# A change to a kernel

A Trainium2 kernel in raw Bass. Each change is traced through the code before it is run; then its result is given, and at the end why.

## The inputs

From the reference program:

~~~python
kernel_name = 'mk_xattn_ffn_d2_seqx_r8_ad4d0c'
~~~

The reference program's inputs, by name, type and shape:

~~~text
x: float32 [2, 512, 128]
ctx_1024: float32 [2, 77, 128]
mask_BxS2_bk0: bool [2, 77]
L0_xattn_Wq: float32 [128, 128]
L0_xattn_Wk: float32 [128, 128]
L0_xattn_Wv: float32 [128, 128]
L0_xattn_Wo: float32 [128, 128]
L0_ffn_W1: float32 [8, 512, 128]
L0_ffn_W2: float32 [8, 128, 512]
L0_ffn_Wr: float32 [8, 128]
L1_xattn_rms_scale: float32 [128]
L1_xattn_q_w: float32 [4, 128, 32]
L1_xattn_kv_w: float32 [2, 1, 128, 32]
L1_xattn_out_w: float32 [4, 32, 128]
L1_ffn_W: float32 [128, 128]
L1_ffn_Wp: float32 [32, 128]
L1_ffn_bp: float32 [32]
L1_ffn_sim: float32 [32, 4]
L1_ffn_temp: float32 [1]
L1_ffn_Wd0: float32 [1, 128]
L1_ffn_Wu0: float32 [128, 1]
L1_ffn_Wd1: float32 [2, 128]
L1_ffn_Wu1: float32 [128, 2]
L1_ffn_Wd2: float32 [4, 128]
L1_ffn_Wu2: float32 [128, 4]
L1_ffn_Wd3: float32 [8, 128]
L1_ffn_Wu3: float32 [128, 8]
~~~

## The kernel

This version passes the check below. Parts that the changes do not touch are left out, as marked.

~~~python
import concourse.bass as bass
from concourse import mybir
from contextlib import ExitStack
P = 128
B, S, D = 2, 512, 128
NT = S // P
TILES = B * NT
NQ, TQ = 4, 2
SQ = TQ * P
KC = 77
KCP = 80
H0, HD0 = 16, 8
GH = 4
G0 = H0 // GH
VS = GH * HD0
NB, BK = 3, 103
KB = (0, 103, 205)
H1, HD1 = 4, 32
E, F = 8, 512
FC = F // P
E1 = 4
RANKS = [1, 2, 4, 8]
RMAX = max(RANKS)
RSUM = E1 * RMAX
PROJ = 32
LAG = 4
NH = 6
NST = 4
NY = 3
PAIRS = FC // 2
UQ = E * PAIRS
UNITS = NQ * UQ
NEVER = -(2.0 ** 100)
CLAMP = 4.605170185988091
EULER = 2.718281828459045
def columns(*widths):
    out, at = {}, 0
    for name, n in widths:
        out[name] = slice(at, at + n)
        at += n
    return out, at
C0, C0W = columns(("ident", P), ("block", GH * KC), ("ones", GH * KC), ("vmask", NB * VS))
W0, W0W = columns(("k", G0 * 96), ("q", G0 * 96), ("v", D), ("o", D))
C1, C1W = columns(("rope", 2 * S), ("kcos", KC), ("ksin", KC), ("block", H1 * KC),
                  ("tie8", E), ("tie4", E1))
W1, W1W = columns(("r", E), ("q", D), ("qrot", D), ("k", D), ("krot", D), ("v", HD1), ("o", D), ("rms", 1),
                  ("pd", PROJ + RSUM), ("base", D), ("up", D), ("bp", PROJ), ("sim", E1 * PROJ), ("temp", 1))
def fused_layers(nc, x, ctx_nat, ctx_t, ctx_4, mask, c0, w0, c1, w1, up_w, down_w, out):
    fp32 = mybir.dt.float32
    f32r = mybir.dt.float32r
    u8 = mybir.dt.uint8
    ALU = mybir.AluOpType
    ACT = mybir.ActivationFunctionType
    AX = mybir.AxisListType
    UH = NB * 2
    with ExitStack() as ctx:
        def sb(name, shape, dt=fp32):
            return ctx.enter_context(nc.sbuf_tensor(name, shape, dt))
        def sem(name):
            return ctx.enter_context(nc.semaphore(name))
        def sems(name, n=B):
            return [sem(f"{name}{k}") for k in range(n)]
        PS = ctx.enter_context(nc.psum_tensor("PS", [P, 8, 512], fp32))
# ... lines 64 to 67 left out
        X = sb("X", [P, TILES, D])
        Z = sb("Z", [P, TILES, D])
        stats = sb("stats", [P, TILES, 6]); mv = sb("mv", [P, TILES, 2])
        rstd = sb("rstd", [P, TILES]); ve = sb("ve", [P, TILES]); mhalf = sb("mhalf", [P, TILES]); one = sb("one", [P, 1])
        ZT = sb("ZT", [P, B * S])
# ... lines 73 to 86 left out
        pick = sb("pick", [P, 2, TILES, E]); gw = sb("gw", [P, 2, TILES]); gate = sb("gate", [P, TILES, E])
        ctxn = sb("ctxn", [KC, B, D]); cstat = sb("cstat", [KC, B]); crms = sb("crms", [KC, B]); mn = sb("mn", [KC, B, D])
        mnT = sb("mnT", [P, B, KC]); Kr = sb("Kr", [P, 2, B, KC]); Kb = sb("Kb", [P, B, H1, KC])
        Kbhi = sb("Kbhi", [P, B, H1 * KC], f32r); Kblo = sb("Kblo", [P, B, H1 * KC], f32r)
        V1 = sb("V1", [KC, B, HD1])
        maskw = sb("maskw", [1, B * KCP // 4], mybir.dt.uint32); keep = sb("keep", [1, B, KC])
        fill = sb("fill", [1, B, H1 * KC], f32r); onesf = sb("onesf", [1, P]); onesr = sb("onesr", [1, P], f32r)
        mx1 = sb("mx1", [P, TILES, H1])
        Q1hi, Q1lo = Zhi, Zlo
        Qr = sb("Qr", [P, 2, SQ]); Pn1 = sb("Pn1", [P, TQ, H1 * KC]); sq = sb("sq", [P, TQ, E1, PROJ])
        flat = PTs[:, :, :, :].rearrange("p u j n -> p (u j n)")
        PT1 = flat[0:KC, 0:H1 * SQ].rearrange("p (h n) -> p h n", h=H1)
        OnT1, rs1, gdT = flat[:, 4 * SQ:5 * SQ], flat[:, 5 * SQ:6 * SQ], flat[0:RSUM, 6 * SQ:7 * SQ]
        pj = sb("pj", [P, TILES, PROJ]); dn = sb("dn", [P, TILES, RSUM])
        ss = sb("ss", [P, TILES]); rn = sb("rn", [P, TILES]); lg = sb("lg", [P, TILES, E1]); mx = sb("mx", [P, TILES])
        ex = sb("ex", [P, TILES, E1]); lw = sb("lw", [P, TILES]); eq = sb("eq", [P, TILES, E1])
        simq = sb("simq", [P, E1, PROJ]); euler = sb("euler", [P, TQ, E1])
        simn = sb("simn", [P, E1, PROJ]); sims = sb("sims", [P, E1]); tscale = sb("tscale", [P, 1])
        ld_x = sems("ld_x"); ld_id = sem("ld_id"); ld_ctx = sem("ld_ctx"); ld_ctx4 = sem("ld_ctx4"); ld_wk = sem("ld_wk"); ld_wq = sem("ld_wq"); ld_wvo = sem("ld_wvo")
        ld_c0 = sem("ld_c0"); ld_c1 = sem("ld_c1"); ld_w1 = sem("ld_w1"); ld_ctxn = sem("ld_ctxn")
        ld_mask = sem("ld_mask"); ld_up = sems("ld_up", NST); ld_down = sem("ld_down")
        dve_step = sem("dve_step"); pool_step = sem("pool_step")
        stats0_ok = sems("stats0_ok"); rstd0_ok = sems("rstd0_ok"); z0_ok = sems("z0_ok"); zt0_ps = sems("zt0_ps"); zt0_ok = sems("zt0_ok")
        stats_ok = sems("stats_ok", NQ); rstd_ok = sems("rstd_ok", NQ); z_ok = sems("z_ok", NQ); zt_ps = sems("zt_ps", NQ); zt_ok = sems("zt_ok", NQ); x_ok = sems("x_ok", NQ)
        warm_ok = sem("warm_ok"); consts = sem("consts"); idr_ok = sem("idr_ok"); kones = sem("kones")
        k_ps = sem("k_ps"); k_hi = sem("k_hi"); k2_ok = sem("k2_ok"); k_ok = sems("k_ok"); v_ps = sem("v_ps"); v_ok = sem("v_ok")
        q_ps = sems("q_ps"); q_hi = sems("q_hi"); q_raw = sem("q_raw"); q_ok = sems("q_ok")
# ... lines 114 to 116 left out
        w_hi = sem("w_hi"); w_up = sem("w_up"); z_hi = sems("z_hi", NQ); zsplit_ok = sems("zsplit_ok", NQ)
        lg_ps = sem("lg_ps"); lg_read = sem("lg_read"); margin = sem("margin"); gw_ok = sem("gw_ok")
        h_ps = sem("h_ps"); silu_ok = sem("silu_ok"); down_ok = sem("down_ok"); y_used = sem("y_used")
        c_ss = sem("c_ss"); c_rms = sem("c_rms"); mn_ok = sem("mn_ok"); mn_ps = sem("mn_ps"); mnt_ok = sem("mnt_ok")
        kv1_ps = sem("kv1_ps"); kv1_read = sem("kv1_read"); kb_ok = sem("kb_ok"); k1_ok = sem("k1_ok"); w1s_ok = sem("w1s_ok"); fill_ok = sem("fill_ok")
        q1_ps = sem("q1_ps"); q1_rot = sem("q1_rot"); q1_hi = sem("q1_hi"); q1_ok = sem("q1_ok")
        nat1_ps = sem("nat1_ps"); sub1_ok = sem("sub1_ok"); exp1_ok = sem("exp1_ok")
        tr1_ps = sem("tr1_ps"); pt1_ok = sem("pt1_ok"); pv1_ok = sem("pv1_ok")
        ont1_ok = sem("ont1_ok"); proj1_ps = sem("proj1_ps")
        sim_ss = sem("sim_ss"); sim_rn = sem("sim_rn"); t_min = sem("t_min"); t_exp = sem("t_exp")
        pd_ps = sem("pd_ps"); pss_ok = sem("pss_ok"); prn_ok = sem("prn_ok"); d_ok = sem("d_ok"); ex_ok = sem("ex_ok")
        gd_ok = sem("gd_ok"); gd_ps = sem("gd_ps"); gdt_ok = sem("gdt_ok"); f_ps = sem("f_ps")
        stored = sem("stored")
        x_d = x.rearrange("b (t p) d -> p (b t) d", p=P)
        out_d = out.rearrange("b (t p) d -> p (b t) d", p=P)
        QBANK = ((1, 2, 3, 4), (1, 2, 3, 1))
        TURN1 = (4, 5, 6, 7)
        OUT0 = (5, 5, 6, 7)
        TURN2 = (6, 6, 6, 0)
        QK = (7, 7, 7, 1)
        NAT1 = ((6, 7), (6, 7), (6, 7), (2, 3))
        PV1 = (6, 6, 6, 0)
        OUT1 = (7, 7, 7, 1)
        TURN3 = (5, 5, 5, 2)
        PD = (5, 5, 5, 3)
        GD = (5, 5, 5, 6)
        LAST = (5, 5, 5, 4)
        ROUTES = (slice(0, 2), slice(2, 4), slice(4, 8))
        def quarter(q):
            return slice(q * TQ, (q + 1) * TQ)
        def columns_of(q):
            return slice(q * SQ, (q + 1) * SQ)
        def tiles(b):
            return slice(b * NT, (b + 1) * NT)
        def tokens(b):
            return slice(b * S, (b + 1) * S)
        block = ctx.enter_context(nc.Block())
        @block.sync
        def _(sp):
            def part(cols):
                return w0[:, cols]
            sp.dma_start(X[:, tiles(0), :], x_d[:, tiles(0), :]).then_inc(ld_x[0], 16)
            sp.dma_start(W0s[:, W0["q"]], part(W0["q"])).then_inc(ld_wq, 16)
            sp.dma_start(X[:, tiles(1), :], x_d[:, tiles(1), :]).then_inc(ld_x[1], 16)
            sp.dma_start(ctx4[:, :, :], ctx_4).then_inc(ld_ctx4, 16)
            sp.dma_start(W0s[:, W0["v"].start:W0["o"].stop], part(slice(W0["v"].start, W0["o"].stop))).then_inc(ld_wvo, 16)
            sp.dma_start(C1s[:, :], c1).then_inc(ld_c1, 16)
            sp.dma_start(W1s[:, :], w1).then_inc(ld_w1, 16)
            sp.dma_start(ctxn[:, :, :], ctx_nat).then_inc(ld_ctxn, 16)
            sp.dma_start(maskw[:, :], mask).then_inc(ld_mask, 16)
            for e in range(NST):
                sp.dma_start(Wst[:, e, :], up_w[e]).then_inc(ld_up[e], 16)
            for half in range(2):
                es = slice(half * E // 2, (half + 1) * E // 2)
                sp.dma_start(W2s[:, es, :, :], down_w[:, es, :, :]).then_inc(ld_down, 16)
            for e in range(NST, E):
                sp.wait_ge(w_up, e - NST + 1)
                sp.dma_start(Wst[:, e - NST, :], up_w[e]).then_inc(ld_up[e - NST], 16)
            for q in range(NQ):
                sp.wait_ge(x_ok[q], 3)
                sp.dma_start(out_d[:, quarter(q), :], X[:, quarter(q), :]).then_inc(stored, 16)
            sp.wait_ge(stored, 16 * NQ)
        @block.gpsimd
        def _(pool):
            def link(ins, count=[0]):
                count[0] += 1
                ins.then_inc(pool_step, 1)
                pool.wait_ge(pool_step, count[0])
            def inverse_root_first(b):
                pool.wait_ge(stats0_ok[b], 1)
                nc.gpsimd.tensor_tensor(rstd[:, tiles(b)], ve[:, tiles(b)], mhalf[:, tiles(b)], ALU.pow).then_inc(rstd0_ok[b], 1)
                pool.wait_ge(rstd0_ok[b], 1)
            def inverse_root(layer, q):
                pool.wait_ge(stats_ok[q], layer)
                nc.gpsimd.tensor_tensor(rstd[:, quarter(q)], ve[:, quarter(q)], mhalf[:, quarter(q)], ALU.pow).then_inc(rstd_ok[q], 1)
                pool.wait_ge(rstd_ok[q], layer)
            def split_weights(e):
                k = e % NST
                pool.wait_ge(ld_up[k], 16 * (e // NST + 1))
                nc.gpsimd.tensor_tensor(W1hi[:, e, :], Wst[:, k, :], one[:, :].broadcast_to([P, F]), ALU.mult).then_inc(w_hi, 1)
                pool.wait_ge(w_hi, e + 1)
                nc.gpsimd.tensor_tensor(W1lo[:, e, :], Wst[:, k, :], W1hi[:, e, :].bitcast(fp32), ALU.subtract).then_inc(w_up, 1)
                pool.wait_ge(w_up, e + 1)
            def proj_norms(q):
                pool.wait_ge(pss_ok, q + 1)
                nc.gpsimd.tensor_tensor(rn[:, quarter(q)], ss[:, quarter(q)], mhalf[:, quarter(q)], ALU.pow).then_inc(prn_ok, 1)
                pool.wait_ge(prn_ok, q + 1)
            def low_rank_power(q):
                pool.wait_ge(d_ok, q + 1)
                nc.gpsimd.tensor_tensor(ex[:, quarter(q), :], euler[:, :, :], ex[:, quarter(q), :], ALU.pow).then_inc(ex_ok, 1)
                pool.wait_ge(ex_ok, q + 1)
# ... lines 208 to 269 left out
        def _(act):
# ... lines 271 to 274 left out
            def copy(to, source):
                return nc.scalar.activation(to, source, ACT.Copy)
            def zt_first(b):
                act.wait_ge(zt0_ps[b], 1)
                copy(ZT[:, tokens(b)], PS[:, 0, :]).then_inc(zt0_ok[b], 1)
            def q_high(b, g):
                act.wait_ge(q_ps[b], g + 1)
                copy(Qaug[0:96, b, g, :], PS[0:96, QBANK[b][g], :]).then_inc(q_hi[b], 1)
                if b:
                    copy(H[32:64, g, :], PS[32:64, QBANK[b][g], :]).then_inc(q_raw, 1)
            def k_high(n):
                act.wait_ge(k_ps, n + 1)
                copy(K2[:, 2 * n:2 * n + 2, :, :].rearrange("p g b k -> p (g b k)"), PS[0:96, 6 + n, 0:2 * B * KC]).then_inc(k_hi, 1)
            def m_rows(b):
                act.wait_ge(m_ps, b + 1)
                for g in (0, 2):
                    copy(Qaug[96:P, b, g, :], PS[32 * g:32 * g + 32, 4, :]).then_inc(m_even, 1)
# ... lines 292 to 299 left out
            def z_split(q):
                act.wait_ge(zt_ps[q], 1)
                copy(Zhi[:, columns_of(q)], PS[:, TURN1[q], 0:SQ]).then_inc(z_hi[q], 1)
                copy(ZT[:, columns_of(q)], PS[:, TURN1[q], 0:SQ]).then_inc(zt_ok[q], 1)
            def key_ones(b):
                act.wait_ge(ld_c0, 16)
                copy(Kaug[96:P, b, :, :], C0s[96:P, C0["ones"]].unsqueeze(1).broadcast_to([32, G0, GH * KC])).then_inc(kones, 1)
# ... lines 307 to 326 left out
            def hidden(u):
                act.wait_ge(h_ps, u + 1)
                if u >= NH:
                    act.wait_ge(down_ok, u - NH + 1)
                nc.scalar.activation(H[:, u % NH, :], PS[:, u % 2, :], ACT.Silu).then_inc(silu_ok, 1)
            def half_tanh(n):
                act.wait_ge(margin, n + 1)
                nc.scalar.activation(gw[:, 0, ROUTES[n]], gw[:, 0, ROUTES[n]], ACT.Tanh, scale=0.5).then_inc(gw_ok, 1)
            def zt_copy(layer, q):
                act.wait_ge(zt_ps[q], layer)
                copy(ZT[:, columns_of(q)], PS[:, (TURN2, TURN3)[layer - 2][q], 0:SQ]).then_inc(zt_ok[q], 1)
            def q1_high(q):
                act.wait_ge(q1_rot, q + 1)
                copy(Q1hi[:, columns_of(q)], Qr[:, 0, :]).then_inc(q1_hi, 1)
            def exp1(q, t, n):
                act.wait_ge(sub1_ok, TQ * q + t + n)
                nc.scalar.activation(Pn1[:, t:t + n, :], Pn1[:, t:t + n, :], ACT.Exp, scale=float(HD1) ** -0.5).then_inc(exp1_ok, n)
            def turned_copy(q, t):
                act.wait_ge(tr1_ps, TQ * q + t + 1)
                if q:
                    act.wait_ge(pv1_ok, q)
                copy(PT1[:, :, t * P:(t + 1) * P], PS[0:KC, NAT1[q][t], :].rearrange("p (h n) -> p h n", h=H1)).then_inc(pt1_ok, 1)
            def low_rank_exp(q):
                act.wait_ge(d_ok, q + 1)
                nc.scalar.activation(ex[:, quarter(q), :], ex[:, quarter(q), :], ACT.Exp).then_inc(ex_ok, 1)
            def gated_down_copy(q):
                act.wait_ge(gd_ps, q + 1)
                copy(gdT, PS[0:RSUM, GD[q], 0:SQ]).then_inc(gdt_ok, 1)
            for u in range(UNITS):
                hidden(u)
# ... lines 357 to 391 left out
            turned_copy(2, 0)
            turned_copy(2, 1)
            zt_copy(2, 3)
            q1_high(3)
            exp1(3, 0, 1)
            exp1(3, 1, 1)
            zt_copy(3, 2)
            turned_copy(3, 0)
            turned_copy(3, 1)
            low_rank_exp(2)
            zt_copy(3, 3)
            gated_down_copy(2)
            low_rank_exp(3)
            gated_down_copy(3)
        @block.vector
        def _(dve):
            def link(ins, count=[0]):
                count[0] += 1
                ins.then_inc(dve_step, 1)
                dve.wait_ge(dve_step, count[0])
            def moments(span, layer, done):
# ... lines 413 to 419 left out
                a, c = (1.0 + e2, e1 * e2) if layer == 2 else (1.0, e1)
                nc.vector.tensor_scalar(ve[:, span], mv[:, span, 1], a, c, ALU.mult, ALU.add).then_inc(done, 1)
            def scaled(span, done):
                for t in range(span.start, span.stop):
                    last = nc.vector.tensor_scalar(Z[:, t, :], X[:, t, :], mv[:, t, 0:1], rstd[:, t:t + 1],
                                                   ALU.subtract, ALU.mult)
                last.then_inc(done, 1)
            def stats_first(b):
                dve.wait_ge(ld_x[b], 16)
                moments(tiles(b), 0, stats0_ok[b])
            def apply_first(b):
                dve.wait_ge(rstd0_ok[b], 1)
                scaled(tiles(b), z0_ok[b])
            def norm_stats(layer, q):
                if layer == 2:
                    dve.wait_ge(y_used, E * (q + 1))
                else:
                    dve.wait_ge(x_ok[q], 1 + layer // 3)
                moments(quarter(q), layer, stats_ok[q])
            def norm_apply(layer, q):
                dve.wait_ge(rstd_ok[q], layer)
                scaled(quarter(q), z_ok[q])
            def add_to_x(q, bank, at):
                nc.vector.tensor_tensor(X[:, quarter(q), :], PS[:, bank, at:at + SQ].rearrange("p (t d) -> p t d", d=D),
                                        X[:, quarter(q), :], ALU.add).then_inc(x_ok[q], 1)
            def k_low(n):
                dve.wait_ge(k_hi, n + 1)
                lo = K2[64:96, 2 * n:2 * n + 2, :, :].rearrange("p g b k -> p (g b k)")
                nc.vector.tensor_tensor(lo, PS[64:96, 6 + n, 0:2 * B * KC], lo.bitcast(fp32), ALU.subtract).then_inc(k2_ok, 1)
            def k_spread():
                dve.wait_ge(k2_ok, 2)
                dve.wait_ge(ld_c0, 16)
                nc.vector.tensor_tensor(Kaug[0:96, 0, :, :].rearrange("p g (i k) -> p g i k", i=GH), K2[:, :, 0, :].bitcast(fp32).unsqueeze(2).broadcast_to([96, G0, GH, KC]),
                                        C0s[0:96, C0["block"]].rearrange("p (i k) -> p i k", i=GH).unsqueeze(1).broadcast_to([96, G0, GH, KC]), ALU.mult).then_inc(k_ok[0], 1)
            def v_blocks(b):
                dve.wait_ge(v_ps, b + 1)
                nc.vector.tensor_tensor(V2[:, b, :, :, :], PS[0:BK, (0, 6)[b], 0:NB * D].rearrange("p (j g v) -> p j g v", j=NB, g=G0),
                                        C0s[0:BK, C0["vmask"]].rearrange("p (j v) -> p j v", j=NB).unsqueeze(2).broadcast_to([BK, NB, G0, VS]), ALU.mult).then_inc(v_ok, 1)
            def q_low(g):
                dve.wait_ge(q_hi[0], g + 1)
                lo = Qaug[32:64, 0, g, :]
                nc.vector.tensor_tensor(lo, PS[32:64, QBANK[0][g], :], lo.bitcast(fp32), ALU.subtract).then_inc(q_ok[0], 1)
            def nat_first(n):
                t, gp = n // 2, n % 2
# ... lines 464 to 468 left out
            def nat_second(n):
                dve.wait_ge(nat_ps, 8 + n + 1)
                nc.vector.tensor_reduce(negm[:, 1, n // G0, n % G0, :], PS[:, 4 + n % 2, 0:GH * KC].rearrange("p (i k) -> p i k", i=GH),
                                        AX.X, ALU.max, negate=True).then_inc(nat_max, 1)
# ... lines 473 to 478 left out
            def m_rows_odd(b):
                dve.wait_ge(m_ps, b + 1)
                for g in (1, 3):
                    nc.vector.tensor_copy(Qaug[96:P, b, g, :], PS[32 * g:32 * g + 32, 4, :]).then_inc(m_odd, 1)
# ... lines 483 to 489 left out
            def z_low(q):
                dve.wait_ge(z_hi[q], 1)
                dve.wait_ge(zt_ok[q], 1)
                nc.vector.tensor_tensor(Zlo[:, columns_of(q)], ZT[:, columns_of(q)], Zhi[:, columns_of(q)].bitcast(fp32),
                                        ALU.subtract).then_inc(zsplit_ok[q], 1)
            def first_residual(q):
                dve.wait_ge(proj_ps, q + 1)
                add_to_x(q, OUT0[q], (q == 1) * SQ)
            def context_norms():
                dve.wait_ge(ld_ctxn, 16)
                link(nc.vector.tensor_tensor(mn[:, :, :], ctxn[:, :, :], ctxn[:, :, :], ALU.mult))
                link(nc.vector.reduce_sum(cstat[:, :], mn[:, :, :], AX.X))
                nc.vector.tensor_scalar(cstat[:, :], cstat[:, :], 1.0 / D, 1e-6, ALU.mult, ALU.add).then_inc(c_ss, 1)
            def temperature():
                dve.wait_ge(ld_w1, 16)
                nc.vector.tensor_scalar_min(tscale[:, :], W1s[:, W1["temp"]], CLAMP).then_inc(t_min, 1)
            def weights_second():
                dve.wait_ge(ld_w1, 16)
                sim = W1s[:, W1["sim"]].rearrange("p (e n) -> p e n", e=E1)
                link(nc.vector.tensor_tensor(simq[:, :, :], sim, sim, ALU.mult))
                link(nc.vector.reduce_sum(sims[:, :], simq[:, :, :], AX.X))
                nc.vector.tensor_scalar_max(sims[:, :], sims[:, :], 1e-24).then_inc(sim_ss, 1)
                link(nc.vector.tensor_scalar_add(W1s[:, W1["rms"]], W1s[:, W1["rms"]], 1.0))
                weights = W1s[:, W1["q"].start:W1["v"].stop]
                nc.vector.tensor_scalar(weights, weights, W1s[:, W1["rms"]], None, ALU.mult).then_inc(w1s_ok, 1)
            def mask_rows():
                dve.wait_ge(ld_mask, 16)
# ... lines 517 to 519 left out
                nc.vector.tensor_scalar(fill[:, :, :].rearrange("p b (i k) -> p b i k", i=H1), keep[:, :, :].unsqueeze(2).broadcast_to([1, B, H1, KC]),
                                        -1.0, -NEVER, ALU.add, ALU.mult).then_inc(fill_ok, 1)
            def context_rows():
                dve.wait_ge(c_rms, 1)
# ... lines 524 to 531 left out
                    last = nc.vector.tensor_tensor(Kr[:, n, :, :], PS[:, 5, n * B * KC:(n + 1) * B * KC].rearrange("p (b k) -> p b k", b=B),
                                                   C1s[:, C1[table]].unsqueeze(1).broadcast_to([P, B, KC]), ALU.mult)
                last.then_inc(kv1_read, 1)
            def directions():
                dve.wait_ge(sim_rn, 1)
                dve.wait_ge(t_exp, 1)
                link(nc.vector.tensor_scalar(sims[:, :], sims[:, :], tscale[:, :], None, ALU.mult))
                link(nc.vector.tensor_tensor(simn[:, :, :], W1s[:, W1["sim"]].rearrange("p (e n) -> p e n", e=E1),
                                             sims[:, :].unsqueeze(2).broadcast_to([P, E1, PROJ]), ALU.mult))
            nc.vector.memset(warm[:, :].bitcast(fp32), 0.0).then_inc(warm_ok, 1)
            stats_first(0)
            apply_first(0)
            k_low(0)
            k_low(1)
            k_spread()
            stats_first(1)
            q_low(0)
            q_low(1)
            apply_first(1)
# ... lines 551 to 575 left out
            def logits_copy(n):
                dve.wait_ge(lg_ps, n + 1)
                ts = ROUTES[n]
                nc.vector.tensor_copy(Lg[:, ts, :], PS[:, 5, 0:(ts.stop - ts.start) * E].rearrange("p (t e) -> p t e", e=E)).then_inc(lg_read, 1)
                dve.wait_ge(lg_read, n + 1)
            def choose(n, rank):
                ts = ROUTES[n]
                nt = ts.stop - ts.start
                def bc(ap):
                    return ap.unsqueeze(2).broadcast_to([P, nt, E])
                row, tied = Lg[:, ts, :], tie[:, ts, :]
                if rank == 1:
                    link(nc.vector.scalar_tensor_tensor(row, pick[:, 0, ts, :], -3.0e38, row, ALU.mult, ALU.add))
                link(nc.vector.tensor_reduce(top[:, rank, ts], row, AX.X, ALU.max))
                if rank == 1:
                    nc.vector.tensor_tensor(gw[:, 0, ts], top[:, 0, ts], top[:, 1, ts], ALU.subtract).then_inc(margin, 1)
                link(nc.vector.tensor_tensor(tied, row, bc(top[:, rank, ts]), ALU.is_equal))
                link(nc.vector.tensor_tensor(tied, tied, C1s[:, C1["tie8"]].unsqueeze(1).broadcast_to([P, nt, E]), ALU.mult))
                link(nc.vector.tensor_reduce(tiem[:, ts], tied, AX.X, ALU.max))
                link(nc.vector.tensor_tensor(pick[:, rank, ts, :], tied, bc(tiem[:, ts]), ALU.is_equal))
            def weigh(n):
                ts = ROUTES[n]
                def bc(ap):
                    return ap.unsqueeze(2).broadcast_to([P, ts.stop - ts.start, E])
# ... lines 600 to 605 left out
                link(nc.vector.tensor_tensor(g, g, tie[:, ts, :], ALU.add))
            def gated(n):
                q, e = n // E, n % E
                dve.wait_ge(down_ok, PAIRS * (n + 1))
                if n:
                    dve.wait_ge(y_used, n)
                for k in range(TQ):
                    t = q * TQ + k
                    last = nc.vector.scalar_tensor_tensor(X[:, t, :], PS[:, 2 + n % NY, k * P:(k + 1) * P], gate[:, t, e:e + 1], X[:, t, :],
                                                          ALU.mult, ALU.add)
                last.then_inc(y_used, 1)
            def rotate(q):
                dve.wait_ge(q1_ps, q + 1)
                at = q % 2 * S
                link(nc.vector.tensor_tensor(Qr[:, :, :].rearrange("p n s -> p (n s)"), PS[:, QK[q], :], C1s[:, C1["rope"].start + at:C1["rope"].start + at + S], ALU.mult))
                nc.vector.tensor_tensor(Qr[:, 0, :], Qr[:, 0, :], Qr[:, 1, :], ALU.add).then_inc(q1_rot, 1)
            def q1_low(q):
                dve.wait_ge(q1_hi, q + 1)
                nc.vector.tensor_tensor(Q1lo[:, columns_of(q)], Qr[:, 0, :], Q1hi[:, columns_of(q)].bitcast(fp32), ALU.subtract).then_inc(q1_ok, 1)
            def subtract_max(q, t):
                dve.wait_ge(nat1_ps, TQ * q + t + 1)
                if q:
                    dve.wait_ge(tr1_ps, TQ * q)
                got = PS[:, NAT1[q][t], 0:H1 * KC].rearrange("p (i k) -> p i k", i=H1)
                most = mx1[:, TQ * q + t, :]
                link(nc.vector.tensor_reduce(most, got, AX.X, ALU.max))
                nc.vector.tensor_tensor(Pn1[:, t, :].rearrange("p (i k) -> p i k", i=H1), got,
                                        most.unsqueeze(2).broadcast_to([P, H1, KC]), ALU.subtract).then_inc(sub1_ok, 1)
            def normalise1(q):
                dve.wait_ge(pv1_ok, q + 1)
                if q:
                    dve.wait_ge(proj1_ps, q)
                link(nc.vector.reciprocal(rs1, PS[:, PV1[q], SQ:2 * SQ]))
                nc.vector.tensor_tensor(OnT1, PS[:, PV1[q], 0:SQ], rs1, ALU.mult).then_inc(ont1_ok, 1)
            def residual1(q):
                dve.wait_ge(proj1_ps, q + 1)
                add_to_x(q, OUT1[q], 0)
            def bc4(ap):
                return ap.unsqueeze(2).broadcast_to([P, TQ, E1])
            def project(q):
                dve.wait_ge(pd_ps, q + 1)
                ts = quarter(q)
                got = PS[:, PD[q], SQ:SQ + TQ * (PROJ + RSUM)].rearrange("p (t c) -> p t c", t=TQ)
                link(nc.vector.tensor_tensor(pj[:, ts, :], got[:, :, 0:PROJ], W1s[:, W1["bp"]].unsqueeze(1).broadcast_to([P, TQ, PROJ]), ALU.add))
                link(nc.vector.tensor_tensor(sq[:, :, 0, :], pj[:, ts, :], pj[:, ts, :], ALU.mult))
                link(nc.vector.reduce_sum(ss[:, ts], sq[:, :, 0, :], AX.X))
                nc.vector.tensor_scalar_max(ss[:, ts], ss[:, ts], 1e-24).then_inc(pss_ok, 1)
                nc.vector.tensor_copy(dn[:, ts, :], got[:, :, PROJ:PROJ + RSUM])
            def match(q):
                ts = quarter(q)
                link(nc.vector.tensor_tensor(sq[:, :, :, :], pj[:, ts, :].unsqueeze(2).broadcast_to([P, TQ, E1, PROJ]),
                                             simn[:, :, :].unsqueeze(1).broadcast_to([P, TQ, E1, PROJ]), ALU.mult))
                link(nc.vector.reduce_sum(lg[:, ts, :], sq[:, :, :, :], AX.X))
            def margins(q):
                ts = quarter(q)
                dve.wait_ge(prn_ok, q + 1)
                link(nc.vector.tensor_tensor(lg[:, ts, :], lg[:, ts, :], bc4(rn[:, ts]), ALU.mult))
                link(nc.vector.reduce_max(mx[:, ts], lg[:, ts, :], AX.X))
                nc.vector.tensor_tensor(ex[:, ts, :], lg[:, ts, :], bc4(mx[:, ts]), ALU.subtract).then_inc(d_ok, 1)
            def choose_one(q):
                ts = quarter(q)
                link(nc.vector.tensor_tensor(eq[:, ts, :], lg[:, ts, :], bc4(mx[:, ts]), ALU.is_equal))
                link(nc.vector.tensor_tensor(eq[:, ts, :], eq[:, ts, :], C1s[:, C1["tie4"]].unsqueeze(1).broadcast_to([P, TQ, E1]), ALU.mult))
                link(nc.vector.reduce_max(mx[:, ts], eq[:, ts, :], AX.X))
                link(nc.vector.tensor_tensor(eq[:, ts, :], eq[:, ts, :], bc4(mx[:, ts]), ALU.is_equal))
                dve.wait_ge(ex_ok, q + 1)
                link(nc.vector.reduce_sum(lw[:, ts], ex[:, ts, :], AX.X))
                link(nc.vector.reciprocal(lw[:, ts], lw[:, ts]))
                link(nc.vector.tensor_tensor(eq[:, ts, :], eq[:, ts, :], bc4(lw[:, ts]), ALU.mult))
                parts = dn[:, ts, :].rearrange("p t (e r) -> p t e r", e=E1)
                nc.vector.tensor_tensor(parts, parts, eq[:, ts, :].unsqueeze(3).broadcast_to([P, TQ, E1, RMAX]), ALU.mult).then_inc(gd_ok, 1)
            def finish(q):
                dve.wait_ge(f_ps, q + 1)
                add_to_x(q, LAST[q], 0)
            norm_apply(1, 1)
            logits_copy(0)
            choose(0, 0)
            choose(0, 1)
            normalise(2)
            weigh(0)
            gated(0)
            weights_second()
            normalise(3)
# ... lines 689 to 730 left out
            for m in range(2, NQ):
                p, r = m - 1, m - 2
                gated(E * m - 1)
                norm_stats(2, p)
                residual1(r)
                norm_apply(2, p)
                norm_stats(3, r)
                gated(E * m)
                norm_apply(3, r)
                rotate(p)
                gated(E * m + 1)
                q1_low(p)
                project(r)
                gated(E * m + 2)
                subtract_max(p, 0)
                subtract_max(p, 1)
                gated(E * m + 3)
                match(r)
                margins(r)
                gated(E * m + 4)
                choose_one(r)
                gated(E * m + 5)
                gated(E * m + 6)
                finish(r)
                if p < 2:
                    normalise1(p)
            gated(E * NQ - 1)
            norm_stats(2, 3)
            norm_apply(2, 3)
            normalise1(2)
            rotate(3)
            residual1(2)
            q1_low(3)
            norm_stats(3, 2)
            subtract_max(3, 0)
            subtract_max(3, 1)
            norm_apply(3, 2)
            project(2)
            normalise1(3)
            match(2)
            residual1(3)
            norm_stats(3, 3)
            margins(2)
            norm_apply(3, 3)
            choose_one(2)
            project(3)
            match(3)
            margins(3)
            choose_one(3)
            finish(2)
            finish(3)
        @block.tensor
        def _(pe):
            def transposes_first(b):
                pe.wait_ge(z0_ok[b], 1)
                for t in range(NT):
                    last = nc.tensor.transpose(PS[:, 0, t * P:(t + 1) * P], Z[:, b * NT + t, :], ident)
                last.then_inc(zt0_ps[b], 1)
            def transposes(layer, q):
                pe.wait_ge(z_ok[q], layer)
                bank = (TURN1, TURN2, TURN3)[layer - 1][q]
                if layer == 1 and q == 1:
                    pe.wait_ge(lg_read, 1)
                if layer == 1 and q == 0:
                    pe.wait_ge(m_even, 4)
                    pe.wait_ge(m_odd, 4)
                if layer == 2 and 1 <= q < 3:
                    pe.wait_ge(ont1_ok, q)
                if layer == 3 and 1 <= q < 3:
                    pe.wait_ge(x_ok[q - 1], 3)
                for t in range(TQ):
                    last = nc.tensor.transpose(PS[:, bank, t * P:(t + 1) * P], Z[:, q * TQ + t, :], ident)
                last.then_inc(zt_ps[q], 1)
            def idle_turns(n, bank):
                for _ in range(n):
                    nc.tensor.matmul(PS[:, bank, :], warm[:, 0:P], warm[:, :], start=True, stop=True)
            def q_proj(b, g):
# ... lines 808 to 812 left out
                nc.tensor.matmul(PS[0:96, QBANK[b][g], :], W0s[:, W0["q"]][:, 96 * g:96 * g + 96],
                                 ZT[:, tokens(b)], start=True, stop=True).then_inc(q_ps[b], 1)
            def nat_first(n):
                t, gp = n // 2, n % 2
# ... lines 817 to 886 left out
            def values(b, j):
                weighted_values(b, j)
                sums(b, j)
# ... lines 890 to 1023 left out
            def q1_proj(q):
                pe.wait_ge(zt_ok[q], 2)
                pe.wait_ge(w1s_ok, 1)
                if 1 <= q < 3:
                    pe.wait_ge(x_ok[q - 1], 2)
                for n, name in enumerate(("q", "qrot")):
                    last = nc.tensor.matmul(PS[:, QK[q], n * SQ:(n + 1) * SQ], W1s[:, W1[name]], ZT[:, columns_of(q)], start=True, stop=True)
                last.then_inc(q1_ps, 1)
            def nat1(q):
# ... lines 1033 to 1036 left out
                for t in range(TQ):
# ... lines 1038 to 1041 left out
                    nc.tensor.matmul(to, Q1lo[:, at], Kbhi[:, b, :], start=False, stop=False)
                    nc.tensor.matmul(to, onesr[:, :], fill[:, b, :], start=False, stop=True).then_inc(nat1_ps, 1)
            def turn(q, t):
                pe.wait_ge(exp1_ok, TQ * q + t + 1)
# ... lines 1046 to 1048 left out
            def values1(q):
                pe.wait_ge(pt1_ok, TQ * (q + 1))
                for column in range(2):
                    for h in range(H1):
                        last = nc.tensor.matmul(PS[HD1 * h:HD1 * (h + 1), PV1[q], column * SQ:(column + 1) * SQ], (V1[:, q // 2, :], ones1[:, :])[column], PT1[:, h, :],
                                                start=True, stop=True)
                last.then_inc(pv1_ok, 1)
            def out1_proj(q):
                pe.wait_ge(ont1_ok, q + 1)
                for t in range(TQ):
                    last = nc.tensor.matmul(PS[:, OUT1[q], t * P:(t + 1) * P], OnT1[:, t * P:(t + 1) * P], W1s[:, W1["o"]], start=True, stop=True)
                last.then_inc(proj1_ps, 1)
            def projections(q):
                pe.wait_ge(zt_ok[q], 3)
                w = PROJ + RSUM
                for t in range(TQ):
                    last = nc.tensor.matmul(PS[:, PD[q], SQ + t * w:SQ + (t + 1) * w], ZT[:, q * SQ + t * P:q * SQ + (t + 1) * P], W1s[:, W1["pd"]], start=True, stop=True)
                last.then_inc(pd_ps, 1)
            def gated_down_rows(q):
                pe.wait_ge(gd_ok, q + 1)
                for t in range(TQ):
                    last = nc.tensor.transpose(PS[0:RSUM, GD[q], t * P:(t + 1) * P], dn[:, q * TQ + t, :], ident)
                last.then_inc(gd_ps, 1)
            def base_product(q):
                for t in range(TQ):
                    nc.tensor.matmul(PS[:, LAST[q], t * P:(t + 1) * P], ZT[:, q * SQ + t * P:q * SQ + (t + 1) * P], W1s[:, W1["base"]], start=(t == 0), stop=False)
            def last_product(q):
                pe.wait_ge(gdt_ok, q + 1)
                if q < NQ - 1:
                    base_product(q)
                for t in range(TQ):
                    last = nc.tensor.matmul(PS[:, LAST[q], t * P:(t + 1) * P], gdT[:, t * P:(t + 1) * P], W1s[0:RSUM, W1["up"]], start=False, stop=(t == TQ - 1))
                last.then_inc(f_ps, 1)
            def keep_clock(n, bank=4):
                for _ in range(n):
                    nc.tensor.matmul(PS[:, bank, :], identr[:, :], W1hi[:, 0, :], start=True, stop=True)
            up(0)
            up(1)
            values(1, 2)
            router(0)
            up(2)
# ... lines 1090 to 1140 left out
            values1(2)
            pe.wait_ge(y_used, NQ * E - 2)
            keep_clock(8)
            transposes(2, 3)
# ... lines 1145 to 1148 left out
            nat1(3)
            keep_clock(4)
            turn(3, 0)
            transposes(3, 2)
            turn(3, 1)
            projections(2)
            values1(3)
            keep_clock(10)
            out1_proj(3)
            keep_clock(10)
            transposes(3, 3)
            keep_clock(2)
            projections(3)
            base_product(3)
            gated_down_rows(2)
            keep_clock(2, 1)
            last_product(2)
            keep_clock(6, 1)
            gated_down_rows(3)
            last_product(3)
def kernel(**inputs):
    import numpy as np
    import concourse.bacc as bacc
    from concourse.bass_utils import run_bass_kernel_spmd as run
    a = {k: np.asarray(v) for k, v in inputs.items()}
    f4 = np.float32
    def pack(cols, width, **parts):
        out = np.zeros((P, width), f4)
        for name, (row, part) in parts.items():
            out[row:row + part.shape[0], cols[name]] = part
        return out
    row = np.arange(P)
    def block_mask(rows, per, heads):
        m = np.zeros((rows, heads, KC), f4)
        m[np.arange(rows), (np.arange(rows) // per) % heads, :] = 1
        return m.reshape(rows, -1)
# ... lines 1185 to 1197 left out
    def rope(pos):
        rad = pos.astype(f4)[None, :] / timescale[:, None]
        sin, cos = np.sin(rad), np.cos(rad)
        return np.tile(np.concatenate([cos, cos]), (H1, 1)), np.tile(np.concatenate([-sin, sin]), (H1, 1))
# ... lines 1202 to 1204 left out
    c1 = pack(C1, C1W, rope=(0, rope_q), kcos=(0, kcos), ksin=(0, ksin), block=(0, block_mask(P, HD1, H1)),
              tie8=(0, np.tile(np.arange(E, 0, -1, dtype=f4), (P, 1))), tie4=(0, np.tile(np.arange(E1, 0, -1, dtype=f4), (P, 1))))
    def thrice(w):
        w = w.T.reshape(D, G0, 1, GH * HD0)
        return np.broadcast_to(w, (D, G0, 3, GH * HD0)).reshape(D, -1)
# ... lines 1210 to 1212 left out
    swap = np.r_[half:HD1, 0:half]
    kw = a["L1_xattn_kv_w"][0, 0]
    downs, ups = np.zeros((D, RSUM), f4), np.zeros((RSUM, D), f4)
    for i, r in enumerate(RANKS):
        downs[:, i * RMAX:i * RMAX + r] = a[f"L1_ffn_Wd{i}"].T
        ups[i * RMAX:i * RMAX + r] = a[f"L1_ffn_Wu{i}"].T
    w1 = pack(W1, W1W, r=(0, a["L0_ffn_Wr"].T), q=(0, qw.reshape(D, -1)), qrot=(0, qw[:, :, swap].reshape(D, -1)),
              k=(0, np.tile(kw, (1, H1))), krot=(0, np.tile(kw[:, swap], (1, H1))), v=(0, a["L1_xattn_kv_w"][1, 0]),
              o=(0, a["L1_xattn_out_w"].reshape(D, D)), rms=(0, a["L1_xattn_rms_scale"][:, None]),
              pd=(0, np.concatenate([a["L1_ffn_Wp"].T, downs], 1)), base=(0, a["L1_ffn_W"].T), up=(0, ups),
              bp=(0, np.tile(a["L1_ffn_bp"], (P, 1))), sim=(0, np.tile(a["L1_ffn_sim"].T.reshape(1, -1), (P, 1))),
              temp=(0, np.tile(a["L1_ffn_temp"], (P, 1))))
    up = a["L0_ffn_W1"].transpose(0, 2, 1)
    down = a["L0_ffn_W2"].reshape(E, D, FC, P).transpose(3, 0, 2, 1)
    mask = np.zeros((B, KCP), np.bool_)
    mask[:, :KC] = a["mask_BxS2_bk0"]
    arrays = {
        "x": a["x"], "ctx_nat": a["ctx_1024"].transpose(1, 0, 2), "ctx_t": a["ctx_1024"].transpose(2, 0, 1).reshape(D, B * KC),
        "ctx_4": np.tile(a["ctx_1024"].transpose(2, 0, 1), (1, 1, GH)),
# ... lines 1232 to 1236 left out
    args = [nc.dram_tensor(n, v.shape, mybir.dt.from_np(v.dtype), kind="ExternalInput").ap() for n, v in arrays.items()]
    args.append(nc.dram_tensor("out", (B, S, D), mybir.dt.float32, kind="ExternalOutput").ap())
# ... lines 1239 to 1241 left out
~~~

## The check

Each version is built for the chip and then run in the instruction-level simulator with its race detector on. The run must end, and the outputs must be finite and agree with the reference within bounds. A version can fail by a data race, a semaphore race, a deadlock, NaN or inf, wrong values, a read of memory that it has not written, or a refusal by the build. The simulator fills memory that was never written with NaN and refuses most reads of bytes that still belong to an earlier tile.

## Change 1, to the kernel above

~~~diff
--- before.py
+++ after.py
@@ -44,7 +44,7 @@
 C1, C1W = columns(("rope", 2 * S), ("kcos", KC), ("ksin", KC), ("block", H1 * KC),
                   ("tie8", E), ("tie4", E1))
 W1, W1W = columns(("r", E), ("q", D), ("qrot", D), ("k", D), ("krot", D), ("v", HD1), ("o", D), ("rms", 1),
-                  ("pd", PROJ + RSUM), ("base", D), ("up", D), ("bp", PROJ), ("sim", E1 * PROJ), ("temp", 1))
+                  ("pd", PROJ + RSUM + E1), ("base", D), ("up", D), ("bp", PROJ), ("sim", E1 * PROJ), ("temp", 1))
 def fused_layers(nc, x, ctx_nat, ctx_t, ctx_4, mask, c0, w0, c1, w1, up_w, down_w, out):
     fp32 = mybir.dt.float32
     f32r = mybir.dt.float32r
@@ -93,7 +93,7 @@
         fill = sb("fill", [1, B, H1 * KC], f32r); onesf = sb("onesf", [1, P]); onesr = sb("onesr", [1, P], f32r)
         mx1 = sb("mx1", [P, TILES, H1])
         Q1hi, Q1lo = Zhi, Zlo
-        Qr = sb("Qr", [P, 2, SQ]); Pn1 = sb("Pn1", [P, TQ, H1 * KC]); sq = sb("sq", [P, TQ, E1, PROJ])
+        Qr = sb("Qr", [P, 2, SQ]); Pn1 = sb("Pn1", [P, TQ, H1 * KC]); sq = sb("sq", [P, TQ, PROJ])
         flat = PTs[:, :, :, :].rearrange("p u j n -> p (u j n)")
         PT1 = flat[0:KC, 0:H1 * SQ].rearrange("p (h n) -> p h n", h=H1)
         OnT1, rs1, gdT = flat[:, 4 * SQ:5 * SQ], flat[:, 5 * SQ:6 * SQ], flat[0:RSUM, 6 * SQ:7 * SQ]
@@ -101,7 +101,7 @@
         ss = sb("ss", [P, TILES]); rn = sb("rn", [P, TILES]); lg = sb("lg", [P, TILES, E1]); mx = sb("mx", [P, TILES])
         ex = sb("ex", [P, TILES, E1]); lw = sb("lw", [P, TILES]); eq = sb("eq", [P, TILES, E1])
         simq = sb("simq", [P, E1, PROJ]); euler = sb("euler", [P, TQ, E1])
-        simn = sb("simn", [P, E1, PROJ]); sims = sb("sims", [P, E1]); tscale = sb("tscale", [P, 1])
+        simn = sb("simn", [P, E1, PROJ]); sims = sb("sims", [P, E1]); offset = sb("offset", [P, E1]); tscale = sb("tscale", [P, 1])
         ld_x = sems("ld_x"); ld_id = sem("ld_id"); ld_ctx = sem("ld_ctx"); ld_ctx4 = sem("ld_ctx4"); ld_wk = sem("ld_wk"); ld_wq = sem("ld_wq"); ld_wvo = sem("ld_wvo")
         ld_c0 = sem("ld_c0"); ld_c1 = sem("ld_c1"); ld_w1 = sem("ld_w1"); ld_ctxn = sem("ld_ctxn")
         ld_mask = sem("ld_mask"); ld_up = sems("ld_up", NST); ld_down = sem("ld_down")
@@ -123,7 +123,7 @@
         nat1_ps = sem("nat1_ps"); sub1_ok = sem("sub1_ok"); exp1_ok = sem("exp1_ok")
         tr1_ps = sem("tr1_ps"); pt1_ok = sem("pt1_ok"); pv1_ok = sem("pv1_ok")
         ont1_ok = sem("ont1_ok"); proj1_ps = sem("proj1_ps")
-        sim_ss = sem("sim_ss"); sim_rn = sem("sim_rn"); t_min = sem("t_min"); t_exp = sem("t_exp")
+        sim_ss = sem("sim_ss"); sim_rn = sem("sim_rn"); g_ok = sem("g_ok"); base_ps = sem("base_ps"); t_min = sem("t_min"); t_exp = sem("t_exp")
         pd_ps = sem("pd_ps"); pss_ok = sem("pss_ok"); prn_ok = sem("prn_ok"); d_ok = sem("d_ok"); ex_ok = sem("ex_ok")
         gd_ok = sem("gd_ok"); gd_ps = sem("gd_ps"); gdt_ok = sem("gdt_ok"); f_ps = sem("f_ps")
         stored = sem("stored")
@@ -141,6 +141,7 @@
         PD = (5, 5, 5, 3)
         GD = (5, 5, 5, 6)
         LAST = (5, 5, 5, 4)
+        UP = (5, 5, 5, 7)
         ROUTES = (slice(0, 2), slice(2, 4), slice(4, 8))
         def quarter(q):
             return slice(q * TQ, (q + 1) * TQ)
@@ -398,9 +399,9 @@
             zt_copy(3, 2)
             turned_copy(3, 0)
             turned_copy(3, 1)
+            gated_down_copy(2)
             low_rank_exp(2)
             zt_copy(3, 3)
-            gated_down_copy(2)
             low_rank_exp(3)
             gated_down_copy(3)
         @block.vector
@@ -538,6 +539,11 @@
                 link(nc.vector.tensor_scalar(sims[:, :], sims[:, :], tscale[:, :], None, ALU.mult))
                 link(nc.vector.tensor_tensor(simn[:, :, :], W1s[:, W1["sim"]].rearrange("p (e n) -> p e n", e=E1),
                                              sims[:, :].unsqueeze(2).broadcast_to([P, E1, PROJ]), ALU.mult))
+                start = W1["pd"].start
+                link(nc.vector.tensor_tensor(simq[:, :, :], W1s[:, start:start + PROJ].unsqueeze(1).broadcast_to([P, E1, PROJ]), simn[:, :, :], ALU.mult))
+                link(nc.vector.reduce_sum(W1s[:, W1["pd"].stop - E1:W1["pd"].stop], simq[:, :, :], AX.X))
+                link(nc.vector.tensor_tensor(simq[:, :, :], W1s[:, W1["bp"]].unsqueeze(1).broadcast_to([P, E1, PROJ]), simn[:, :, :], ALU.mult))
+                nc.vector.reduce_sum(offset[:, :], simq[:, :, :], AX.X).then_inc(g_ok, 1)
             nc.vector.memset(warm[:, :].bitcast(fp32), 0.0).then_inc(warm_ok, 1)
             stats_first(0)
             apply_first(0)
@@ -642,41 +648,52 @@
                 add_to_x(q, OUT1[q], 0)
             def bc4(ap):
                 return ap.unsqueeze(2).broadcast_to([P, TQ, E1])
-            def project(q):
+            def projected(q):
+                return PS[:, PD[q], SQ:SQ + TQ * (PROJ + RSUM + E1)].rearrange("p (t c) -> p t c", t=TQ)
+            def lengths(q):
                 dve.wait_ge(pd_ps, q + 1)
                 ts = quarter(q)
-                got = PS[:, PD[q], SQ:SQ + TQ * (PROJ + RSUM)].rearrange("p (t c) -> p t c", t=TQ)
-                link(nc.vector.tensor_tensor(pj[:, ts, :], got[:, :, 0:PROJ], W1s[:, W1["bp"]].unsqueeze(1).broadcast_to([P, TQ, PROJ]), ALU.add))
-                link(nc.vector.tensor_tensor(sq[:, :, 0, :], pj[:, ts, :], pj[:, ts, :], ALU.mult))
-                link(nc.vector.reduce_sum(ss[:, ts], sq[:, :, 0, :], AX.X))
+                link(nc.vector.tensor_tensor(pj[:, ts, :], projected(q)[:, :, 0:PROJ], W1s[:, W1["bp"]].unsqueeze(1).broadcast_to([P, TQ, PROJ]), ALU.add))
+                link(nc.vector.tensor_tensor(sq[:, :, :], pj[:, ts, :], pj[:, ts, :], ALU.mult))
+                link(nc.vector.reduce_sum(ss[:, ts], sq[:, :, :], AX.X))
                 nc.vector.tensor_scalar_max(ss[:, ts], ss[:, ts], 1e-24).then_inc(pss_ok, 1)
-                nc.vector.tensor_copy(dn[:, ts, :], got[:, :, PROJ:PROJ + RSUM])
-            def match(q):
-                ts = quarter(q)
-                link(nc.vector.tensor_tensor(sq[:, :, :, :], pj[:, ts, :].unsqueeze(2).broadcast_to([P, TQ, E1, PROJ]),
-                                             simn[:, :, :].unsqueeze(1).broadcast_to([P, TQ, E1, PROJ]), ALU.mult))
-                link(nc.vector.reduce_sum(lg[:, ts, :], sq[:, :, :, :], AX.X))
-            def margins(q):
-                ts = quarter(q)
-                dve.wait_ge(prn_ok, q + 1)
-                link(nc.vector.tensor_tensor(lg[:, ts, :], lg[:, ts, :], bc4(rn[:, ts]), ALU.mult))
-                link(nc.vector.reduce_max(mx[:, ts], lg[:, ts, :], AX.X))
-                nc.vector.tensor_tensor(ex[:, ts, :], lg[:, ts, :], bc4(mx[:, ts]), ALU.subtract).then_inc(d_ok, 1)
             def choose_one(q):
                 ts = quarter(q)
+                dve.wait_ge(g_ok, 1)
+                link(nc.vector.tensor_tensor(lg[:, ts, :], projected(q)[:, :, PROJ + RSUM:], offset[:, :].unsqueeze(1).broadcast_to([P, TQ, E1]), ALU.add))
+                link(nc.vector.reduce_max(mx[:, ts], lg[:, ts, :], AX.X))
+                nc.vector.tensor_tensor(ex[:, ts, :], lg[:, ts, :], bc4(mx[:, ts]), ALU.subtract)
                 link(nc.vector.tensor_tensor(eq[:, ts, :], lg[:, ts, :], bc4(mx[:, ts]), ALU.is_equal))
                 link(nc.vector.tensor_tensor(eq[:, ts, :], eq[:, ts, :], C1s[:, C1["tie4"]].unsqueeze(1).broadcast_to([P, TQ, E1]), ALU.mult))
                 link(nc.vector.reduce_max(mx[:, ts], eq[:, ts, :], AX.X))
                 link(nc.vector.tensor_tensor(eq[:, ts, :], eq[:, ts, :], bc4(mx[:, ts]), ALU.is_equal))
+                nc.vector.tensor_tensor(dn[:, ts, :].rearrange("p t (e r) -> p t e r", e=E1),
+                                        projected(q)[:, :, PROJ:PROJ + RSUM].rearrange("p t (e r) -> p t e r", e=E1),
+                                        eq[:, ts, :].unsqueeze(3).broadcast_to([P, TQ, E1, RMAX]), ALU.mult).then_inc(gd_ok, 1)
+            def margins(q):
+                ts = quarter(q)
+                dve.wait_ge(gd_ok, q + 1)
+                dve.wait_ge(prn_ok, q + 1)
+                nc.vector.tensor_tensor(ex[:, ts, :], ex[:, ts, :], bc4(rn[:, ts]), ALU.mult).then_inc(d_ok, 1)
+            def weights_one(q):
+                ts = quarter(q)
                 dve.wait_ge(ex_ok, q + 1)
                 link(nc.vector.reduce_sum(lw[:, ts], ex[:, ts, :], AX.X))
                 link(nc.vector.reciprocal(lw[:, ts], lw[:, ts]))
-                link(nc.vector.tensor_tensor(eq[:, ts, :], eq[:, ts, :], bc4(lw[:, ts]), ALU.mult))
-                parts = dn[:, ts, :].rearrange("p t (e r) -> p t e r", e=E1)
-                nc.vector.tensor_tensor(parts, parts, eq[:, ts, :].unsqueeze(3).broadcast_to([P, TQ, E1, RMAX]), ALU.mult).then_inc(gd_ok, 1)
+            def base_residual(q):
+                dve.wait_ge(base_ps, q + 1)
+                if q < NQ - 1:
+                    dve.wait_ge(f_ps, q + 1)
+                at = SQ * (q < NQ - 1)
+                link(nc.vector.tensor_tensor(X[:, quarter(q), :], PS[:, LAST[q], at:at + SQ].rearrange("p (t d) -> p t d", d=D),
+                                             X[:, quarter(q), :], ALU.add))
             def finish(q):
                 dve.wait_ge(f_ps, q + 1)
-                add_to_x(q, LAST[q], 0)
+                for k in range(TQ):
+                    t = q * TQ + k
+                    last = nc.vector.scalar_tensor_tensor(X[:, t, :], PS[:, UP[q], k * P:(k + 1) * P], lw[:, t:t + 1], X[:, t, :],
+                                                          ALU.mult, ALU.add)
+                last.then_inc(x_ok[q], 1)
             norm_apply(1, 1)
             logits_copy(0)
             choose(0, 0)
@@ -740,17 +757,18 @@
                 rotate(p)
                 gated(E * m + 1)
                 q1_low(p)
-                project(r)
+                lengths(r)
                 gated(E * m + 2)
                 subtract_max(p, 0)
                 subtract_max(p, 1)
                 gated(E * m + 3)
-                match(r)
+                choose_one(r)
+                gated(E * m + 4)
                 margins(r)
-                gated(E * m + 4)
-                choose_one(r)
                 gated(E * m + 5)
+                weights_one(r)
                 gated(E * m + 6)
+                base_residual(r)
                 finish(r)
                 if p < 2:
                     normalise1(p)
@@ -765,19 +783,21 @@
             subtract_max(3, 0)
             subtract_max(3, 1)
             norm_apply(3, 2)
-            project(2)
+            lengths(2)
             normalise1(3)
-            match(2)
+            choose_one(2)
             residual1(3)
             norm_stats(3, 3)
             margins(2)
             norm_apply(3, 3)
-            choose_one(2)
-            project(3)
-            match(3)
+            weights_one(2)
+            base_residual(2)
+            finish(2)
+            lengths(3)
+            choose_one(3)
             margins(3)
-            choose_one(3)
-            finish(2)
+            base_residual(3)
+            weights_one(3)
             finish(3)
         @block.tensor
         def _(pe):
@@ -1060,7 +1080,8 @@
                 last.then_inc(proj1_ps, 1)
             def projections(q):
                 pe.wait_ge(zt_ok[q], 3)
-                w = PROJ + RSUM
+                pe.wait_ge(g_ok, 1)
+                w = PROJ + RSUM + E1
                 for t in range(TQ):
                     last = nc.tensor.matmul(PS[:, PD[q], SQ + t * w:SQ + (t + 1) * w], ZT[:, q * SQ + t * P:q * SQ + (t + 1) * P], W1s[:, W1["pd"]], start=True, stop=True)
                 last.then_inc(pd_ps, 1)
@@ -1070,14 +1091,16 @@
                     last = nc.tensor.transpose(PS[0:RSUM, GD[q], t * P:(t + 1) * P], dn[:, q * TQ + t, :], ident)
                 last.then_inc(gd_ps, 1)
             def base_product(q):
+                at = SQ * (q < NQ - 1)
                 for t in range(TQ):
-                    nc.tensor.matmul(PS[:, LAST[q], t * P:(t + 1) * P], ZT[:, q * SQ + t * P:q * SQ + (t + 1) * P], W1s[:, W1["base"]], start=(t == 0), stop=False)
+                    last = nc.tensor.matmul(PS[:, LAST[q], at + t * P:at + (t + 1) * P], ZT[:, q * SQ + t * P:q * SQ + (t + 1) * P], W1s[:, W1["base"]], start=True, stop=True)
+                last.then_inc(base_ps, 1)
             def last_product(q):
                 pe.wait_ge(gdt_ok, q + 1)
                 if q < NQ - 1:
                     base_product(q)
                 for t in range(TQ):
-                    last = nc.tensor.matmul(PS[:, LAST[q], t * P:(t + 1) * P], gdT[:, t * P:(t + 1) * P], W1s[0:RSUM, W1["up"]], start=False, stop=(t == TQ - 1))
+                    last = nc.tensor.matmul(PS[:, UP[q], t * P:(t + 1) * P], gdT[:, t * P:(t + 1) * P], W1s[0:RSUM, W1["up"]], start=True, stop=True)
                 last.then_inc(f_ps, 1)
             def keep_clock(n, bank=4):
                 for _ in range(n):
@@ -1155,14 +1178,15 @@
             values1(3)
             keep_clock(10)
             out1_proj(3)
-            keep_clock(10)
+            keep_clock(2)
+            gated_down_rows(2)
+            keep_clock(2)
+            last_product(2)
+            keep_clock(4)
             transposes(3, 3)
             keep_clock(2)
             projections(3)
             base_product(3)
-            gated_down_rows(2)
-            keep_clock(2, 1)
-            last_product(2)
             keep_clock(6, 1)
             gated_down_rows(3)
             last_product(3)
@@ -1219,7 +1243,7 @@
     w1 = pack(W1, W1W, r=(0, a["L0_ffn_Wr"].T), q=(0, qw.reshape(D, -1)), qrot=(0, qw[:, :, swap].reshape(D, -1)),
               k=(0, np.tile(kw, (1, H1))), krot=(0, np.tile(kw[:, swap], (1, H1))), v=(0, a["L1_xattn_kv_w"][1, 0]),
               o=(0, a["L1_xattn_out_w"].reshape(D, D)), rms=(0, a["L1_xattn_rms_scale"][:, None]),
-              pd=(0, np.concatenate([a["L1_ffn_Wp"].T, downs], 1)), base=(0, a["L1_ffn_W"].T), up=(0, ups),
+              pd=(0, np.concatenate([a["L1_ffn_Wp"].T, downs, np.zeros((D, E1), f4)], 1)), base=(0, a["L1_ffn_W"].T), up=(0, ups),
               bp=(0, np.tile(a["L1_ffn_bp"], (P, 1))), sim=(0, np.tile(a["L1_ffn_sim"].T.reshape(1, -1), (P, 1))),
               temp=(0, np.tile(a["L1_ffn_temp"], (P, 1))))
     up = a["L0_ffn_W1"].transpose(0, 2, 1)
~~~

### Trace

1. Hunks in order.
- `W1["pd"]` grows from 64 to 68 columns; everything after it shifts by 4.
- `sq` shrinks from `[P, TQ, E1, PROJ]` to `[P, TQ, PROJ]`; `offset` `[P, 4]` is added.
- Semaphores `g_ok` and `base_ps` are added; `UP = (5, 5, 5, 7)` is added.
- ACT: `gated_down_copy(2)` moves ahead of `low_rank_exp(2)` and `zt_copy(3, 3)`.
- `directions` gains four DVE instructions on `simq`, the last columns of `pd`, and `offset`.
- `project`/`match` become `lengths`; `choose_one`, `margins`, `weights_one`, `base_residual` and `finish` are rewritten.
- The DVE calls are reordered in the `m` loop and the tail.
- PE: `projections` waits on `g_ok` and uses w = 68; `base_product` becomes its own group with `base_ps`; `last_product` writes `UP[q]`; the tail is reordered.
- Host: `pd` gets four zero columns.

2. Shapes and space. PROJ + RSUM + E1 = 32 + 32 + 4 = 68, and the host part is 32 + 32 + 4 wide, so `pack` matches. In PSUM, `SQ + 2*68` = 392 of 512 columns, within one bank. Per partition, `sq` falls from 1024 B to 256 B, while W1s and `offset` grow by 16 B each. SBUF use falls. The visible semaphores number under the 256 on the core, of which some are reserved, and two more do not change that.

3. Who writes the four new columns before PE reads them? The w1 load brings zeros, then `reduce_sum(W1s[:, W1["pd"].stop - E1:W1["pd"].stop], ...)` writes g on DVE. The only printed reader is `projections`, which waits `g_ok` 1. That increment sits on the `offset` reduction, issued after the linked W1s write. The order holds. `simq` had its earlier use in `weights_second`, which closed with a link.

4. Is `g_ok` reached before PE needs it? The call of `directions` is in left-out lines, either 551-575 or 689-730, both ahead of the `m` loop. The old `match(0)` needed its `simn`. `projections(0)` waits for `zt_ok[0]` 3, which needs `norm_apply(3, 0)` inside m = 2. DVE has passed `directions` by then, so the new wait adds no cycle.

5. Algebra. The new column is g[d, e] = sum over n of Wp.T[d, n]·simn[e, n]. The offset is the sum of bp·simn. So z·g + offset equals the old pj·simn. `rn` is positive (`ss` is clamped at 1e-24), so argmax may be taken before the scaling, and `ex = (lg - mx) * rn` equals the old margin. The old weight 1/sum multiplied the selected down rows; now `lw` multiplies the up product per token. Tokens lie on partitions there, so `lw[:, t:t + 1]` is the right scalar. The base product stays unscaled, as before. Only rounding changes, which would matter just for near-ties.

6. DVE hazards in `choose_one`. `lg` and `mx` are linked. The subtraction into `ex` has no link; does anything read it early? The next four instructions touch `lg`, `mx`, `eq`. `margins` waits `gd_ok` q+1, carried by the `dn` product issued after `ex` and after several linked instructions on the strict FIFO queue. The overwrite of `mx` comes after two links, so the unlinked reader is finished. `dn` has its increment on the writing instruction.

7. Operands. Each DVE instruction has at most one PSUM tensor: `projected(q)` with `offset` or `eq`, and `PS[:, UP[q], ...]` with X; `lw` is a pointer scalar. This obeys the Trainium skill's PSUM page. The 4-D view `p t (e r)` over stride 68 has three free dimensions, as the former `parts` had.

8. Bank 5 for q = 0, 1, 2. `projections` fills 256:392. DVE reads it in `lengths` and `choose_one`. `gated_down_rows` waits `gd_ok` and writes 0:256. ACT copies it and raises `gdt_ok`. `last_product` waits `gdt_ok`, puts base at 256:512 over the consumed logits, and up at 0:256. Could DVE read the base while PE writes up in the same bank? `base_residual` for q < 3 also does `dve.wait_ge(f_ps, q + 1)`, which closes it. Each matmul is its own `start=True` group, so clearing the bank's bits loses no partial sum.

9. Reuse of bank 5. `transposes(3, q)` for q = 1, 2 waits `x_ok[q-1]` 3. The third increment is the last instruction of `finish`, behind the linked `base_residual`. X is therefore read from PSUM completely before the bank is rewritten. `x_ok` still counts three per quarter, since `base_residual` increments only `dve_step`.

10. q = 3 banks. PD is 3, GD is 6, base is 4, up is 7. The tail clocks after `base_product(3)` use bank 1, so nothing rewrites bank 4. DVE `base_residual(3)` reads bank 4 after `base_ps` 4 while PE is in 1, 6 or 7. Bank 7's last reader is `residual1(2)`; `last_product(3)` needs `gdt_ok` 4, hence `gd_ok` 4, issued by DVE much later. Bank 1's reader `residual1(3)` precedes `norm_apply(3, 3)`, on which `transposes(3, 3)` waits. The new `keep_clock` calls write bank 4 before the base.

11. The tail, walked for a cycle. PE: `out1_proj(3)` needs `ont1_ok` 4 from `normalise1(3)`. `gated_down_rows(2)` needs `gd_ok` 3, from `choose_one(2)` right after it; that needs `pd_ps` 3, already issued by PE. ACT then runs `gated_down_copy(2)`, giving `gdt_ok` 3 and `f_ps` 3. DVE: `residual1(3)` needs `proj1_ps` 4, issued earlier. `margins(2)` needs `prn_ok` 3 after `pss_ok` 3. `norm_apply(3, 3)` releases `transposes(3, 3)`. `weights_one(2)` needs `ex_ok` 3 from ACT's `low_rank_exp(2)`, now behind the satisfied copy. `finish(2)` follows.

12. Then `zt_copy(3, 3)`, `projections(3)`, `base_product(3)`, `lengths(3)`, `choose_one(3)` give `gd_ok` 4; `margins(3)` gives `d_ok` 4; ACT runs `low_rank_exp(3)`, then the copy on `gd_ps` 4. DVE waits `base_ps` 4, `ex_ok` 4, `f_ps` 4 in order, and none of them needs DVE work after `margins(3)`. No cycle. The Pool call order is left out, but the DVE order of its inputs (`stats_ok`, `pss_ok`, `d_ok`) is unchanged.

13. Loop for r = 0, m = 2. `gd_ok` 1 now comes after gated(19) instead of after gated(20), `d_ok` 1 after gated(20), `ex_ok` after gated(21), and `f_ps` is waited after gated(22), where it was before. PE meets `gd_ok` no later relative to `y_used`. `ex_ok` 3 comes from `d_ok` 3, which DVE issues after waiting `ex_ok` 2, so Pool and ACT increments stay ordered.

14. `gdT` reuse: `gated_down_copy(3)` waits `gd_ps` 4, whose transposes follow `last_product(2)` on PE; matmuls complete in program order by the tensor-engine page. `gdT` sits at 6·SQ, away from `PT1`, `OnT1` and `rs1`, so the earlier copy overlaps none of them.

15. Weighing. No fault was found. The riskiest access is base written over the logits in bank 5 and read beside up; `gd_ok` through `gdt_ok` and the `f_ps` wait in `base_residual` close it. What remains is rounding in the argmax and the unseen call sites. The forecast is a pass.

Verdict before the run: it passes the check (chance of passing: 87 in 100).

### Result

The version passed the check. It also gave the right result on a Trainium2 chip.

## Why change 1 passed

A near version failed with a data race:

~~~text
PsumBankConflict: PSUM bank conflict (core 0): DVE READ(PS) and the earlier PE WRITE(PS) both use PSUM bank 5, partitions 0-31, and nothing orders them: the earlier instruction is PE instruction #741 and engine DVE is only synchronized with PE instructions through #739.
Prior Instruction I-2398 :  PE Matmult out=[dt.float32@PS_set+2688:[[4096, 128], [1, 128]]] in=[dt.float32@W1s_set+877:[[1166, 32], [1, 128]], dt.float32@PTs_set+1664:[[6144, 32], [1, 128]]] start_tensor_calc=True stop_tensor_calc=True tile_size=(32, 128) tile_position=(0, 0)  update:S[f_ps]++1
[cut]
~~~

From that version to this one:

~~~diff
--- before.py
+++ after.py
@@ -683,4 +683,6 @@
             def base_residual(q):
                 dve.wait_ge(base_ps, q + 1)
+                if q < NQ - 1:
+                    dve.wait_ge(f_ps, q + 1)
                 at = SQ * (q < NQ - 1)
                 link(nc.vector.tensor_tensor(X[:, quarter(q), :], PS[:, LAST[q], at:at + SQ].rearrange("p (t d) -> p t d", d=D),
~~~

The weak place is PSUM bank 5 for quarters 0 to 2, where `LAST` and `UP` are both 5. `base_product` puts the base at columns 256:512 and raises `base_ps`. With no wait between, `last_product` then writes the up product at columns 0:256 and raises `f_ps`. The columns are disjoint, but the message forbids an unordered DVE read and PE write of one bank. The Trainium skill's PSUM page gives the same rule by bank and quadrant.

`base_residual` reads the base half after `dve.wait_ge(base_ps, q + 1)`. Alone, that orders DVE only behind the base matmuls. The near version stopped there. Its message names PE #741, writing at offset 2688 = 5·512 + 128, the second up tile, with `update:S[f_ps]++1`. DVE was synchronized only through #739, likely the last base matmul.

This version adds `if q < NQ - 1: dve.wait_ge(f_ps, q + 1)`. Since `f_ps` sits on the last up matmul and matmuls complete in program order, both products are finished before the read. Quarter 3 needs no such wait: its base is in bank 4 and its up product in bank 7. Before the next quarter reuses bank 5, `transposes(3, q)` for q = 1 and 2 waits for `x_ok[q - 1]` to reach 3, raised by `finish` after the linked base read.

The trace in hindsight. The forecast was right. Step 8 decided it: it asked whether the base read could meet the up write in bank 5 and closed that with `dve.wait_ge(f_ps, q + 1)`, the line whose absence raced in the near version. Steps 4, 12 and 13 rested partly on left-out lines: the call of `directions` and the Pool order. The passing run settles, for the simulator, that these cause no deadlock or semaphore race, and that the rounding in the argmax stays within bounds for the inputs run. The reported chip run separately gave the right result.

To carry over. When one accumulation group is split into two products with their own semaphores but one shared PSUM bank, check that the reader of the first also waits for the later write into that bank, or that this write waits for the reader, even at disjoint columns.
